# A change to a kernel

A Trainium2 kernel in raw Bass. Each change is traced through the code before it is run; then its result is given, and at the end why.

## The inputs

The reference program's inputs, by name, type and shape:

~~~text
x: float32 [4, 512, 256]
ctx_768: float32 [4, 512, 192]
L0_xattn_Wq: float32 [256, 1024]
L0_xattn_Wk: float32 [192, 1024]
L0_xattn_Wv: float32 [192, 1024]
L0_xattn_Wo: float32 [1024, 256]
L0_xattn_bo: float32 [256]
L0_xattn_q_down: float32 [256, 32]
L0_xattn_q_up: float32 [32, 1024]
L0_xattn_q_alpha: float32 [1]
L0_xattn_k_down: float32 [192, 32]
L0_xattn_k_up: float32 [32, 1024]
L0_xattn_k_alpha: float32 [1]
L0_xattn_v_down: float32 [192, 32]
L0_xattn_v_up: float32 [32, 1024]
L0_xattn_v_alpha: float32 [1]
L0_xattn_o_down: float32 [1024, 32]
L0_xattn_o_up: float32 [32, 256]
L0_xattn_o_alpha: float32 [1]
L0_xattn_Wk_ipa: float32 [192, 1024]
L0_xattn_Wv_ipa: float32 [192, 1024]
L0_ffn_wg1: float32 [256, 64]
L0_ffn_bg1: float32 [64]
L0_ffn_wg2: float32 [64, 8]
L0_ffn_w_in: float32 [8, 256, 512]
L0_ffn_w_out: float32 [8, 512, 256]
L1_xattn_Wq: float32 [256, 512]
L1_xattn_Wk: float32 [192, 512]
L1_xattn_Wv: float32 [192, 512]
L1_xattn_Wout: float32 [512, 256]
L1_xattn_bout: float32 [256]
L1_ffn_w_gate: float32 [1024, 256]
L1_ffn_w_up: float32 [1024, 256]
L1_ffn_w_down: float32 [256, 1024]
~~~

## The kernel

This version passes the check below. Parts that the changes do not touch are left out, as marked.

~~~python
from contextlib import ExitStack
import concourse.bass as bass
from concourse import mybir
F32 = mybir.dt.float32
FR = mybir.dt.float32r
BF16 = mybir.dt.bfloat16
F16 = mybir.dt.float16
I32 = mybir.dt.int32
U32 = mybir.dt.uint32
ALU = mybir.AluOpType
ACT = mybir.ActivationFunctionType
AX = mybir.AxisListType
P = 128
BANK = 512
B, N, D = 4, 512, 256
C = 192
CR = C // 2
QT = N // P
TILES = B * QT
KC = D // P
DH = 64
RANK = 32
EPS = 1e-5
SCALE = DH ** -0.5
IPA = 4
class Signal:
    def __init__(self, sem, per=1, by=None):
        self.sem, self.per, self.by = sem, per, by
# ... lines 29 to 34 left out
class Chain:
    def __init__(self, eng, sem, start=0):
        self.eng, self.sem, self.n = eng, sem, start
    def link(self, ins, by=0):
        self.n += 1
        ins.then_inc(self.sem, 1)
        self.eng.wait_ge(self.sem, self.n)
# ... lines 42 to 44 left out
def pool_copy(pool, out, in_, one):
    p, m, n = in_.shape
    return pool.tensor_tensor(out, in_, one[0:p, :].rearrange("p (a o) -> p a o", o=1).broadcast_to([p, m, n]), ALU.mult)
def layernorm_stats(nc, ctx, tag, X, stats):
# ... lines 49 to 52 left out
    def dve():
        v = nc.vector
        for t in range(TILES):
            last = v.bn_stats(st[:, t, :], X[:, t, :])
        ch = Chain(v, sem_chain)
        ch.link(last)
        for t in range(TILES):
            last = v.bn_aggr(mv[:, t, :], st[:, t, :])
        ch.link(last)
        v.tensor_scalar(ve[:, :], mv[:, :, 1], EPS, None, ALU.add).then_inc(sem_var, 1)
        v.wait_ge(sem_std, 1)
        ch.link(v.reciprocal(rstd[:, :], sd[:, :]))
        ch.link(v.tensor_tensor(tmp[:, :], rstd[:, :], rstd[:, :], ALU.mult))
        ch.link(v.tensor_tensor(sd[:, :], tmp[:, :], ve[:, :], ALU.mult))
        ch.link(v.tensor_scalar(tmp[:, :], sd[:, :], -0.5, 1.5, ALU.mult, ALU.add))
        ch.link(v.tensor_tensor(rstd[:, :], rstd[:, :], tmp[:, :], ALU.mult))
    def act():
        a = nc.scalar
# ... lines 71 to 84 stand in the diff
        order += [("i", 0)]
    OTB = OC // 4
    order += [("o", k) for k in range(OTB)]
    for qt in range(QT):
        if qt + 1 < QT:
            order += [("o", (qt + 1) * OTB + k) for k in range(OTB)]
        order += [("y", qt)]
# ... lines 92 to 95 left out
    with ctx:
        def sb(name, shape, dt):
            return ctx.enter_context(nc.sbuf_tensor(f"{tag}_{name}", shape, dt))
        signals = []
        def sem(name, per=1, by=None):
# ... lines 101 to 113 stand in the diff
        xn = sb("xn", [P, QT, D], F32)
        XT = [sb(f"XT{s}", [P, KC, N], FR) for s in "hl"]
        craw = raws[1][0:CR, 0:2 * N].rearrange("p (c n) -> p c n", n=N)
# ... lines 117 to 133 stand in the diff
            alpha = sb("alpha", [P, 4], F32)
            alr = sb("alr", [P, 4], F32)
            WI = O[0:CR, 0:2, :]
            WJ = O[0:CR, 2:4, :]
            ci = sb("ci", [CR, 2, B * IPA], F32)
            KF = sb("KF", [P, OC, B, IPA], F32)
            KI = sb("KI", [P, B, 2 * heads, IPA], FR)
            VB = raws[0][:, 0:B * VBC].rearrange("p (b n) -> p b n", n=VBC)
            VWO = sb("VWO", [DH, B, D], F32)
            SI = sb("SI", [P, (QT + 1) * heads, IPA], F32)
            mi = sb("mi", [P, QT * heads], F32)
            PIT = sb("PIT", [DH, N], F32)
        w_loaded = [sem(f"w{k}_loaded") for k in range(4)]
        small_loaded = sem("small_loaded")
        ipa_loaded = sem("ipa_loaded")
# ... lines 149 to 154 stand in the diff
        w_split = sem("w_split")
        alpha_ready = sem("alpha_ready")
# ... lines 157 to 163 stand in the diff
        xn_ready = sem("xn_ready", 1, "dve")
        ctx_hi = sem("ctx_hi", 1, "pool")
        ctx_split = sem("ctx_split", 1, "pool")
# ... lines 167 to 179 stand in the diff
        ipa_sub = sem("ipa_sub", 2, "dve")
        ipa_exp = sem("ipa_exp", 1, "act")
        ipa_p = sem("ipa_p", 3, "dve")
        x_done = sem("x_done", QT, "dve")
        ln_dve, ln_act = layernorm_stats(nc, ctx, tag, X, stats)
# ... lines 185 to 187 left out
        nlora = 4 if ipa else 0
        def wait(eng, s, b, k):
            eng.wait_ge(s.sem, s.at(b, k))
        block = ctx.enter_context(nc.Block())
        @block.sync
        def _(sp):
            start(sp, signals, "sp")
            if x_in is not None:
                sp.dma_start(X[:, :, :], x_in).then_inc(x_loaded.sem, 16)
            if ipa:
                sp.dma_start(downT[:, :, :], w["downT"]).then_inc(small_loaded.sem, 16)
                sp.dma_start(alpha[:, :], w["alpha"]).then_inc(small_loaded.sem, 16)
            sp.dma_start(bias[:, :], w["bias"]).then_inc(small_loaded.sem, 16)
            for k, name in enumerate(WNAMES):
# ... lines 202 to 206 left out
                if ipa:
                    if k >= 1:
                        sp.wait_ge(lora_ready.sem, k)
                    sp.dma_start(up[:, 0:(D if name == "o" else HD)], w["up"][name]).then_inc(w_loaded[k].sem, 16)
                if ipa and k == 0:
                    sp.dma_start(WI, w["k_ipa"]).then_inc(ipa_loaded.sem, 16)
                    sp.dma_start(WJ, w["v_ipa"]).then_inc(ipa_loaded.sem, 16)
                    for kc in range(2):
                        sp.dma_start(ci[:, kc, :].rearrange("p (b t) -> p b t", t=IPA),
                                     ctx_t[:, kc, :].rearrange("p (b n) -> p b n", n=N)[:, :, N - IPA:N]
                                     ).then_inc(ipa_loaded.sem, 16)
            sp.wait_ge(w_split.sem, 4)
            if ipa:
                sp.wait_ge(ipa_kvc.sem, 2)
            with sp.Fori(0, B) as b:
# ... lines 222 to 239 stand in the diff
                pool_copy(pool, CT[0][:, :, :], craw[:, :, :], stats["one"]).then_inc(ctx_hi.sem, 1)
# ... lines 241 to 251 stand in the diff
            mm = pe.matmul
            def three(out, lhs, rhs, first=True, last=True):
                mm(out, lhs[0], rhs[0], start=first, stop=False)
                mm(out, lhs[0], rhs[1], start=False, stop=False)
                return mm(out, lhs[1], rhs[0], start=False, stop=last)
            if ipa:
                for k, name in enumerate(WNAMES):
# ... lines 259 to 263 left out
                    for j in range(4):
                        bank = ps[:, 4 * (k % 2) + j, :]
                        if name == "o":
                            for i in range(2):
                                c = 2 * j + i
                                last = mm(bank[:, i * D:(i + 1) * D], downT[:, k, c * P:(c + 1) * P], up[:, 0:D],
# ... lines 270 to 284 left out
                for b in range(B):
                    for c in range(OC):
                        last = mm(ps[0:DH, b, 0:D], VB[:, b, c * DH:(c + 1) * DH], raw[1][:, c * D:(c + 1) * D],
                                  start=(c == 0), stop=(c == OC - 1))
                last.then_inc(ipa_vwo.sem, 1)
            pe.wait_ge(w_split.sem, 4)
            pe.wait_ge(prologue_done.sem, 1)
            with pe.Fori(0, B) as b:
                def bank(u):
                    wait(pe, pj_free, b, USE[u] - 1)
                    return ps[:, PJ_BANK + USE[u] % 2, :]
                def project(s, c):
                    W, X2, r = (WQ, XT, P) if s == "q" else (WK, CT, CR)
                    o = bank((s, c))
                    for kc in range(2):
                        last = three(o, [a[0:r, kc, c * P:(c + 1) * P] for a in W], [a[0:r, kc, :] for a in X2],
                                     kc == 0, kc == 1)
# ... lines 302 to 337 stand in the diff
                    o = bank(("x", kc))
                    for t in range(QT):
                        last = pe.transpose(o[:, t * P:(t + 1) * P], xn[:, t, kc * P:(kc + 1) * P], ident[:, :])
                    last.then_inc(pj_filled.sem, 1)
                wait(pe, ctx_split, b, 1)
                for kt in range(QT):
                    for half in range(HALVES):
                        o = bank(("v", kt * HALVES + half))
                        for kc in range(2):
                            last = three(o, [a[:, kc, kt * P:(kt + 1) * P] for a in CT],
                                         [a[:, kc, half * BANK:(half + 1) * BANK] for a in WV], kc == 0, kc == 1)
                        last.then_inc(pj_filled.sem, 1)
                wait(pe, pj_free, b, USE["x", KC - 1] + 1)
                project("q", 0)
                project("k", 0)
# ... lines 353 to 362 stand in the diff
                    wait(pe, ipa_p, b, 3)
                    o = bank(("i", 0))
                    for qt in range(QT):
                        last = pe.transpose(o[:, qt * P:(qt + 1) * P],
                                            SI[:, qt * heads:(qt + 2) * heads, :].rearrange("p h t -> p (h t)"),
                                            ident[:, :])
                    last.then_inc(pj_filled.sem, 1)
                wait(pe, o_ready, b, heads)
                def turn_out(qt):
                    for k in range(OTB):
                        o = bank(("o", qt * OTB + k))
                        for c in range(4):
                            last = pe.transpose(o[:, c * P:(c + 1) * P],
                                                O[:, qt, (4 * k + c) * P:(4 * k + c + 1) * P], ident[:, :])
                        last.then_inc(pj_filled.sem, 1)
                turn_out(0)
                for qt in range(QT):
# ... lines 380 to 382 left out
                    wait(pe, pj_free, b, USE["o", qt * OTB + OTB - 1] + 1)
# ... lines 384 to 391 left out
        def _(act):
            start(act, signals, "act")
            a = act
            def copy(out, in_, scale=1.0):
                return a.activation(out, in_, ACT.Copy, scale=scale)
            ln_act()
            a.wait_ge(small_loaded.sem, 48 if ipa else 16)
            if ipa:
                copy(alr[:, :], alpha[:, :], 1.0 / RANK).then_inc(alpha_ready.sem, 1)
            for k, name in enumerate(WNAMES):
                if ipa:
# ... lines 403 to 406 left out
                copy(split_of[name][0][:, :, :], raw[k % 2][0:r, :].rearrange("p (c n) -> p c n", c=split_of[name][0].shape[1])
                     ).then_inc(w_hi.sem, 1)
            if ipa:
                a.wait_ge(ipa_vwo.sem, 1)
                for b in range(B):
                    last = copy(VWO[:, b, :], ps[0:DH, b, 0:D])
                last.then_inc(ipa_kvc.sem, 1)
            with act.Fori(0, B) as b:
                def filled(u):
                    wait(a, pj_filled, b, USE[u] + 1)
# ... lines 417 to 430 stand in the diff
                    for half in range(HALVES):
                        n = BANK // DH
                        copy(VH[:, kt, half * n:(half + 1) * n, 0:DH],
# ... lines 434 to 450 stand in the diff
                    wait(a, ipa_sub, b, 2)
                    a.activation(SI[:, 0:QT * heads, :], SI[:, 0:QT * heads, :], ACT.Exp).then_inc(ipa_exp.sem, 1)
                def out_hi(qt):
                    if qt >= 2:
                        wait(a, pj_filled, b, USE["y", qt - 2] + 1)
                    for k in range(OTB):
                        copy(OT[0][qt % 2][:, 4 * k:4 * k + 4, :],
                             filled(("o", qt * OTB + k)).rearrange("p (c n) -> p c n", n=P)).then_inc(pj_hi.sem, 1)
                for qt in range(QT):
                    out_hi(qt)
        @block.vector
        def _(v):
            start(v, signals, "dve")
            chain = Chain(v, dve_chain.sem)
            if x_in is not None:
# ... lines 466 to 469 left out
            for k, name in enumerate(WNAMES):
# ... lines 471 to 478 left out
                hi, lo = split_of[name]
                v.tensor_tensor(lo[:, :, :].rearrange("p c n -> p (c n)"), raw[k % 2][0:r, :],
                                hi[:, :, :].bitcast(F32).rearrange("p c n -> p (c n)"), ALU.subtract).then_inc(w_split.sem, 1)
            if ipa:
# ... lines 483 to 486 left out
                for h in range(2):
                    r = slice(h * DH, (h + 1) * DH)
                    for b in range(B):
                        last = v.tensor_copy(
                            VB[r, b, 0:OC * (DH + 2 * IPA)].rearrange("p (c k) -> p c k", k=DH + 2 * IPA)[:, :, h * IPA:(h + 1) * IPA],
                            ps[r, 7, 0:OC * B * IPA].rearrange("p (c b t) -> p c b t", b=B, t=IPA)[:, :, b, :])
                last.then_inc(ipa_kvc.sem, 1)
                kf = KF[:, :, :, :].rearrange("p c b t -> p b c t")
                ki = KI[:, :, :, :].rearrange("p b (c h s) t -> p b c h s t", h=2, s=2)
                for h in range(2):
                    for d in range(2):
                        for b in range(B):
                            last = v.tensor_copy(ki[d * DH:(d + 1) * DH, b, :, h, 0, :], kf[h * DH:(h + 1) * DH, b, :, :])
                chain.link(last)
                kh = KI[:, :, :, :].bitcast(F32).rearrange("p b (c h s) t -> p b c h s t", h=2, s=2)
                for h in range(2):
                    for b in range(B):
                        r = slice(h * DH, (h + 1) * DH)
                        last = v.tensor_tensor(ki[r, b, :, h, 1, :], kf[r, b, :, :], kh[r, b, :, h, 0, :], ALU.subtract)
                chain.link(last)
                for h in range(2):
# ... lines 508 to 519 stand in the diff
                    wait(v, pj_hi, b, HI[u] + 1)
                    return ps[:, PJ_BANK + USE[u] % 2, :]
                def minus(out, in0, scale, in1):
# ... lines 523 to 537 stand in the diff
                    tile = bass.ds(b * QT + t, 1)
# ... lines 539 to 544 stand in the diff
                for kt in range(QT):
                    for half in range(HALVES):
                        n = BANK // DH
                        o = hi_done(("v", kt * HALVES + half)).rearrange("p (h d) -> p h d", d=DH)
                        v.tensor_tensor(VL[:, kt, half * n:(half + 1) * n, :], o,
                                        VH[:, kt, half * n:(half + 1) * n, 0:DH], ALU.subtract).then_inc(pj_free.sem, 1)
                heads_lo("q", 0)
                heads_lo("k", 0)
                def normalise(head):
                    wait(v, pv_done, b, 4 * head + 4)
                    o = ps[:, O_BANK + head % 2, 0:QT * (DH + 1)].rearrange("p (q e) -> p q e", e=DH + 1)
                    v.reciprocal(rz[:, head % 2, :], o[:, :, DH]).then_inc(o_rz.sem, 1)
                    wait(v, o_rz, b, head + 1)
                    v.tensor_tensor(O[:, :, head * DH:(head + 1) * DH], o[:, :, 0:DH],
# ... lines 559 to 581 stand in the diff
                    wait(v, ipa_exp, b, 1)
                    v.tensor_reduce(mi[:, :], SI[:, 0:QT * heads, :], AX.X, ALU.add).then_inc(ipa_p.sem, 1)
                    wait(v, ipa_p, b, 1)
                    v.reciprocal(mi[:, :], mi[:, :]).then_inc(ipa_p.sem, 1)
                    wait(v, ipa_p, b, 2)
                    v.tensor_tensor(SI[:, 0:QT * heads, :], SI[:, 0:QT * heads, :], bcast(mi[:, :], IPA), ALU.mult).then_inc(ipa_p.sem, 1)
                    wait(v, pj_filled, b, USE["i", 0] + 1)
                    v.tensor_copy(PIT[:, :], ps[0:DH, PJ_BANK + USE["i", 0] % 2, :]).then_inc(pj_free.sem, 1)
                def out_lo(qt):
                    for k in range(OTB):
                        u = ("o", qt * OTB + k)
                        v.tensor_tensor(OT[1][qt % 2][:, 4 * k:4 * k + 4, :],
                                        hi_done(u).rearrange("p (c n) -> p c n", n=P),
                                        OT[0][qt % 2][:, 4 * k:4 * k + 4, :].bitcast(F32),
                                        ALU.subtract).then_inc(pj_free.sem, 1)
                out_lo(0)
                for qt in range(QT):
                    if qt + 1 < QT:
                        out_lo(qt + 1)
                    wait(v, pj_filled, b, USE["y", qt] + 1)
                    tile = bass.ds(b * QT + qt, 1)
                    xt = X[:, tile, :].rearrange("p o n -> p (o n)")
                    v.tensor_tensor(xt, ps[:, PJ_BANK + USE["y", qt] % 2, 0:D], xt, ALU.add).then_inc(pj_free.sem, 1)
                    wait(v, pj_free, b, USE["y", qt] + 1)
                    v.tensor_tensor(xt, xt, bias[:, :], ALU.add).then_inc(x_done.sem, 1)
def mixture(nc, tag, X, ident, stats, w):
# ... lines 608 to 610 left out
    RING = 3
    ctx = ExitStack()
    with ctx:
        def sb(name, shape, dt):
            return ctx.enter_context(nc.sbuf_tensor(f"{tag}_{name}", shape, dt))
        signals = []
        def sem(name, per=1, by=None):
            signals.append(Signal(ctx.enter_context(nc.semaphore(f"{tag}_{name}")), per, by))
            return signals[-1]
        ps = ctx.enter_context(nc.psum_tensor(f"{tag}_ps", [P, 8, BANK], F32))
        IN_BANK, Y_BANK = 0, 4
        xn = sb("xn", [P, QT, D], F32)
        XT = [sb(f"XT{s}", [P, KC, TILES * P], FR) for s in "hl"]
        wg1 = sb("wg1", [P, KC, G], F32)
        WG = [sb(f"WG{s}", [P, KC, P], FR) for s in "hl"]
# ... lines 626 to 630 left out
        which = sb("which", [P, TILES, E], U32)
# ... lines 632 to 639 left out
        WI = [sb(f"WI{s}", [P, 2, KC, H], FR) for s in "hl"]
        WU = [sb(f"WU{s}", [P, 2, HC, D], FR) for s in "hl"]
        hf = sb("hf", [P, RING, N], F32)
        HT = [sb(f"HT{s}", [P, 2, HC, N], FR) for s in "hl"]
# ... lines 644 to 650 left out
        chain_sem = sem("chain")
# ... lines 652 to 668 left out
        def wait(eng, s, b, k):
            eng.wait_ge(s.sem, s.at(b, k))
# ... lines 671 to 687 left out
        def _(pool):
# ... lines 689 to 691 left out
            def split(j, turn):
                pool.wait_ge(w_loaded[j].sem, turn * 32 + 32)
                pool_copy(pool, WI[0][:, j, :, :], rin[:, j, :, :], stats["one"])
                pool_copy(pool, WU[0][:, j, :, :], rout[:, j, :, :], stats["one"]).then_inc(w_hi.sem, 1)
                pool.wait_ge(w_hi.sem, turn * 2 + j + 1)
                pool.tensor_tensor(WI[1][:, j, :, :], rin[:, j, :, :], WI[0][:, j, :, :].bitcast(F32), ALU.subtract)
                pool.tensor_tensor(WU[1][:, j, :, :], rout[:, j, :, :], WU[0][:, j, :, :].bitcast(F32),
                                   ALU.subtract).then_inc(w_split[j].sem, 1)
# ... lines 700 to 706 left out
        def _(pe):
            start(pe, signals, "pe")
            mm = pe.matmul
# ... lines 710 to 764 left out
        def _(a):
# ... lines 766 to 768 left out
            with a.Fori(0, B) as b:
                for kc in range(KC):
                    wait(a, xt_filled, b, kc + 1)
                    a.activation(XT[0][:, kc, bass.ds(b * N, N)], ps[:, kc, :], ACT.Copy).then_inc(xt_hi.sem, 1)
                wait(a, z_filled, b, 1)
                wait(a, l_filled, b, 0)
                a.activation(GT[:, :], ps[0:G, 2, :], ACT.Gelu, bias=bg1[:, :]).then_inc(g_ready.sem, 1)
            a.wait_ge(l_sub.sem, 1)
            a.activation(L[:, :, :], L[:, :, :], ACT.Exp).then_inc(l_exp.sem, 1)
            with a.Fori(0, E // 2) as e:
                for n in range(STEPS * HC):
                    s = n // HC
                    wait(a, in_filled, e, n + 1)
                    wait(a, h_split, e, n - RING + 1)
# ... lines 783 to 785 left out
                    a.activation(HT[0][:, s % 2, n % HC, :], ps[:, IN_BANK + n % 4, :], ACT.Gelu).then_inc(h_ready.sem, 1)
        @block.vector
        def _(v):
# ... lines 789 to 796 left out
            v.tensor_tensor(WG[1][:, :, 0:G], wg1[:, :, :], WG[0][:, :, 0:G].bitcast(F32),
                            ALU.subtract).then_inc(wg_split.sem, 1)
            with v.Fori(0, B) as b:
# ... lines 800 to 805 left out
                for kc in range(KC):
                    wait(v, xt_hi, b, kc + 1)
                    v.tensor_tensor(XT[1][:, kc, bass.ds(b * N, N)], ps[:, kc, :],
                                    XT[0][:, kc, bass.ds(b * N, N)].bitcast(F32), ALU.subtract).then_inc(xt_split.sem, 1)
                wait(v, l_filled, b, 1)
                v.tensor_copy(L[:, bass.ds(b * QT, QT), :].rearrange("p t e -> p (t e)"),
                              ps[:, 3, 0:QT * E]).then_inc(l_copied.sem, 1)
# ... lines 813 to 821 left out
            v.tensor_tensor(L[:, :, :], L[:, :, :], bcast(best[:, :, 0], E), ALU.subtract).then_inc(l_sub.sem, 1)
# ... lines 823 to 833 left out
            with v.Fori(0, E // 2) as e:
                def split(n):
                    wait(v, h_ready, e, n + 1)
                    s = n // HC
                    v.tensor_tensor(HT[1][:, s % 2, n % HC, :], hf[:, n % RING, :],
                                    HT[0][:, s % 2, n % HC, :].bitcast(F32), ALU.subtract).then_inc(h_split.sem, 1)
# ... lines 840 to 854 left out
def bit_ffn(nc, tag, X, ident, identb, stats, w, out):
# ... lines 856 to 861 left out
    with ctx:
        def sb(name, shape, dt):
            return ctx.enter_context(nc.sbuf_tensor(f"{tag}_{name}", shape, dt))
        signals = []
        def sem(name, per=1, by=None):
            signals.append(Signal(ctx.enter_context(nc.semaphore(f"{tag}_{name}")), per, by))
            return signals[-1]
        pg = ctx.enter_context(nc.psum_tensor(f"{tag}_pg", [P, 4, BANK], F32))
        pt = ctx.enter_context(nc.psum_tensor(f"{tag}_pt", [P, 2, 2 * BANK], BF16))
        py = ctx.enter_context(nc.psum_tensor(f"{tag}_py", [P, 2, BANK], F32))
# ... lines 872 to 890 left out
        chain_sem = sem("chain")
# ... lines 892 to 911 left out
        def wait(eng, s, b, k):
            eng.wait_ge(s.sem, s.at(b, k))
        block = ctx.enter_context(nc.Block())
        @block.sync
        def _(sp):
# ... lines 917 to 919 left out
            with sp.Fori(0, B) as b:
                for t in range(QT):
                    tile = bass.ds(b * QT + t, 1)
                    wait(sp, x_added, b, t + 1)
                    sp.dma_start(out[:, tile, :], X[:, tile, :]).then_inc(stored.sem, 16)
            sp.wait_ge(stored.sem, 16 * TILES)
        @block.tensor
        def _(pe):
            start(pe, signals, "pe")
            mm = pe.matmul
            pe.wait_ge(ones_ready.sem, 1)
            pe.wait_ge(sums_ready.sem, 1)
            mm(py[:, 0, 0:4], ones[:, :], wsum[:, :], start=True, stop=True).then_inc(sums_filled.sem, 1)
# ... lines 933 to 995 left out
        def _(v):
# ... lines 997 to 1018 left out
            with v.Fori(0, B) as b:
                done = [0]
                def link(ins):
                    done[0] += 1
                    ins.then_inc(turn_chain.sem, 1)
                    wait(v, turn_chain, b, done[0])
                def quantise_x(t):
# ... lines 1026 to 1037 left out
                    v.tensor_scalar(xq[:, q, :], xn[:, q, :], MAGIC, None, ALU.subtract).then_inc(xq_ready.sem, 1)
# ... lines 1039 to 1050 left out
                def quantise_h(t):
# ... lines 1052 to 1055 left out
                    v.tensor_scalar(hq[:, q, :], hs[:, q, :], MAGIC, MAGIC, ALU.add,
                                    ALU.subtract).then_inc(hq_ready.sem, 1)
# ... lines 1058 to 1070 left out
def network(nc, a, out):
    with ExitStack() as ctx:
        def sb(name, shape, dt):
            return ctx.enter_context(nc.sbuf_tensor(name, shape, dt))
        X = sb("X", [P, TILES, D], F32)
        ident = sb("ident", [P, P], F32)
        identb = sb("identb", [P, P], BF16)
        stats = {
# ... lines 1079 to 1081 left out
            "one": sb("one", [P, 1], F32),
# ... lines 1083 to 1085 left out
        with nc.Block() as block:
            @block.gpsimd
            def _(pool):
                pool.memset(stats["one"][:, :], 1.0)
                pool.memset(ident[:, :], 0.0).then_inc(ident_cleared, 1)
                pool.wait_ge(ident_cleared, 1)
                pool.affine_select(out=ident[:, :], in_=ident[:, :], compare_op=ALU.not_equal, fill=1.0, base=0,
                                   pattern=[[-1, P]], channel_multiplier=1).then_inc(ident_set, 1)
                pool.wait_ge(ident_set, 1)
                pool.tensor_copy(identb[:, :], ident[:, :])
        tiles = "(t p) d -> p t d"
# ... lines 1097 to 1103 stand in the diff
            "k_ipa": chunks(a["L0_xattn_Wk_ipa"], CR), "v_ipa": chunks(a["L0_xattn_Wv_ipa"], CR),
        }, ctx_t, heads=16, ipa=True, x_in=a["x"].rearrange(tiles, p=P))
        mixture(nc, "M", X, ident, stats, {
            "wg1": chunks(a["L0_ffn_wg1"], P), "wg2": a["L0_ffn_wg2"], "bg1": a["bg1"],
# ... lines 1108 to 1114 stand in the diff
        bit_ffn(nc, "F", X, ident, identb, stats, {
            "gate": chunks(a["gateT"], P), "up": chunks(a["upT"], P), "down": chunks(a["downwT"], P),
        }, out.rearrange(tiles, p=P))
def kernel(**inputs):
# ... lines 1119 to 1127 left out
    a["x"] = i["x"].reshape(B * N, D)
    a["ctxT"] = i["ctx_768"].reshape(B * N, C).T
# ... lines 1130 to 1149 left out
~~~

## The check

Each version is built for the chip and then run in the instruction-level simulator with its race detector on. The run must end, and the outputs must be finite and agree with the reference within bounds. A version can fail by a data race, a semaphore race, a deadlock, NaN or inf, wrong values, a read of memory that it has not written, or a refusal by the build. The simulator fills memory that was never written with NaN and refuses most reads of bytes that still belong to an earlier tile.

## Change 1, to the kernel above

~~~diff
--- before.py
+++ after.py
@@ -71,14 +71,18 @@
         a.wait_ge(sem_var, 1)
         a.activation(sd[:, :], ve[:, :], ACT.Sqrt).then_inc(sem_std, 1)
     return dve, act
-def attention(nc, tag, X, ident, stats, w, ctx_t, heads, ipa, x_in=None):
+def attention(nc, tag, X, ident, identb, stats, w, ctx_t, heads, ipa, x_in=None):
     HD = heads * DH
     PAIRS = heads // 2
     OC = HD // P
     HALVES = HD // BANK
     T = heads * QT
     KEYS = N - IPA if ipa else N
-    LAG_T, LAG_SPLIT, LAG_PV, RING = 2, 3, 4, 3
+    LAG, LAG_PV, RING, PRING, SLOTS = 6, 9, 3, 4, 3
+    def s_use(g):
+        return g + max(0, g - 1) // 4
+    def row_use(head):
+        return 5 * head + 5
     order = [("x", k) for k in range(KC)] + [("v", k) for k in range(QT * HALVES)]
     order += [(s, c) for c in range(PAIRS) for s in "qk"]
     if ipa:
@@ -101,13 +105,13 @@
             signals.append(Signal(ctx.enter_context(nc.semaphore(f"{tag}_{name}")), per, by))
             return signals[-1]
         ps = ctx.enter_context(nc.psum_tensor(f"{tag}_ps", [P, 8, BANK], F32))
-        S_BANK, PT_BANK, O_BANK, PJ_BANK = 0, 2, 4, 6
+        S_BANK, ST_BANK, O_BANK, PJ_BANK = 0, 2, 4, 6
         WQ = [sb(f"WQ{s}", [P, KC, HD], FR) for s in "hl"]
         WK = [sb(f"WK{s}", [CR, 2, HD], FR) for s in "hl"]
         WV = [sb(f"WV{s}", [CR, 2, HD], FR) for s in "hl"]
         WO = [sb(f"WO{s}", [P, OC, D], FR) for s in "hl"]
         VBC = (OC + 1) * DH
-        RAW = max(2 * HD, RING * N, B * VBC if ipa else 0)
+        RAW = max(2 * HD, 4 * N, B * VBC if ipa else 0)
         raws = [sb(f"raw{s}", [P, RAW], F32) for s in "01"]
         raw = [r[:, 0:2 * HD] for r in raws]
         bias = sb("bias", [P, D], F32)
@@ -117,17 +121,21 @@
         CT = [sb(f"CT{s}", [CR, 2, N], FR) for s in "hl"]
         VH = sb("VH", [P, QT, heads, DH + 1], BF16)
         VL = sb("VL", [P, QT, heads, DH], F16)
-        QQ = sb("QQ", [P, 2, 2, N], FR)
-        KK = sb("KK", [P, 2, 4, N], FR)
+        QQ = sb("QQ", [P, SLOTS, 2, N], FR)
+        KH = sb("KH", [P, SLOTS, 2, N], FR)
+        KS = raws[1][:, 2 * N:4 * N].bitcast(FR).rearrange("p (c n) -> p c n", n=N)
         pr = raws[0][:, 0:RING * N].rearrange("p (r n) -> p r n", n=N)
-        PH = sb("PH", [P, RING, N], F16)
-        PL = sb("PL", [P, RING, N], F16)
-        nm = sb("negmax", [P, 4], F32)
+        PH = sb("PH", [P, PRING, N], F16)
+        PL = sb("PL", [P, PRING, N], F16)
+        nm = sb("negmax", [P, 8], F32)
+        nms = sb("negmax_split", [P, 2, QT, 2], BF16)
         rz = sb("rz", [P, 2, QT], F32)
         O = sb("O", [P, QT, HD], F32)
-        OTodd = [sb(f"OT{s}", [P, OC * P], FR) for s in "hl"]
+        OTodd = [sb(f"OT{s}", [P, max(OC * P, 2 * N)], FR) for s in "hl"]
+        QM = OTodd[0][:, 0:2 * N].rearrange("p (h n) -> p h n", n=N)
+        KM = OTodd[1][:, 0:2 * N].rearrange("p (h n) -> p h n", n=N)
         OT = [[XT[s][:, :, :].rearrange("p k n -> p (k n)")[:, 0:OC * P].rearrange("p (c n) -> p c n", n=P),
-               OTodd[s][:, :].rearrange("p (c n) -> p c n", n=P)] for s in range(2)]
+               OTodd[s][:, 0:OC * P].rearrange("p (c n) -> p c n", n=P)] for s in range(2)]
         if ipa:
             downT = O[CR:P, :, :]
             up = xn[CR:P, :, :].rearrange("p t n -> p (t n)")
@@ -149,6 +157,8 @@
         x_loaded = sem("x_loaded")
         ctx_loaded = sem("ctx_loaded", 16, "sp")
         k_doubled = sem("k_doubled", 32 * PAIRS, "sp")
+        m_loaded = sem("m_loaded", 32 * heads, "sp")
+        km_rows = sem("km_rows", 2, "dve")
         lora_ready = sem("lora_ready")
         w_ready = sem("w_ready")
         w_hi = sem("w_hi")
@@ -157,7 +167,6 @@
         cleared = sem("cleared")
         ipa_kv = sem("ipa_kv")
         ipa_kvc = sem("ipa_kvc")
-        ipa_k_ready = sem("ipa_k_ready")
         ipa_vwo = sem("ipa_vwo")
         prologue_done = sem("prologue_done")
         dve_chain = sem("dve_chain")
@@ -167,13 +176,12 @@
         pj_filled = sem("pj_filled", len(order), "pe")
         pj_hi = sem("pj_hi", len(split), "act")
         pj_free = sem("pj_free", len(order), "dve")
-        ipa_cols = sem("ipa_cols", PAIRS, "pool")
-        s_filled = sem("s_filled", T, "pe")
-        max_ready = sem("max_ready", T, "dve")
+        s_filled = sem("s_filled", 5 * heads, "pe")
+        s_read = sem("s_read", 5 * heads, "dve")
+        nm_split = sem("nm_split", 2 * heads, "dve")
+        st_filled = sem("st_filled", T, "pe")
         p_ready = sem("p_ready", T, "act")
-        pt_filled = sem("pt_filled", T, "pe")
-        ph_ready = sem("ph_ready", T, "act")
-        pl_ready = sem("pl_ready", T, "dve")
+        pl_ready = sem("pl_ready", T, "pool")
         pv_done = sem("pv_done", T, "pe")
         o_rz = sem("o_rz", heads, "dve")
         o_ready = sem("o_ready", heads, "dve")
@@ -222,18 +230,21 @@
                 wait(sp, ctx_split, b, 0)
                 sp.dma_start(craw[:, :, :], ctx_t[:, :, bass.ds(b * N, N)]).then_inc(ctx_loaded.sem, 16)
                 for c in range(PAIRS):
-                    q = c % 2
                     wait(sp, pj_free, b, USE["k", c] + 1)
-                    sp.dma_start(KK[DH:P, q, 0:2, 0:KEYS].bitcast(F32), KK[0:DH, q, 0:2, 0:KEYS].bitcast(F32)).then_inc(k_doubled.sem, 16)
-                    sp.dma_start(KK[0:DH, q, 2:4, 0:KEYS].bitcast(F32), KK[DH:P, q, 2:4, 0:KEYS].bitcast(F32)).then_inc(k_doubled.sem, 16)
+                    slot = c % SLOTS
+                    sp.dma_start(KH[DH:P, slot, 0, :].bitcast(F32), KH[0:DH, slot, 0, :].bitcast(F32)).then_inc(k_doubled.sem, 16)
+                    sp.dma_start(KH[0:DH, slot, 1, :].bitcast(F32), KH[DH:P, slot, 1, :].bitcast(F32)).then_inc(k_doubled.sem, 16)
+                    for h in range(2):
+                        wait(sp, st_filled, b, 8 * (c - 1) + 4 * (h + 1))
+                        r = slice(h * DH, (h + 1) * DH)
+                        sp.dma_start(QM[r, h, :].bitcast(F32), QQ[r, slot, h, :].bitcast(F32)).then_inc(m_loaded.sem, 16)
+                        sp.dma_start(KM[r, h, :].bitcast(F32), KS[r, c % 2, :].bitcast(F32)).then_inc(m_loaded.sem, 16)
         @block.gpsimd
         def _(pool):
             start(pool, signals, "pool")
             pool.memset(VH[:, :, :, DH:DH + 1], 1.0).then_inc(cleared.sem, 1)
             if ipa:
                 pool.memset(SI[:, QT * heads:(QT + 1) * heads, :], 0.0).then_inc(cleared.sem, 1)
-            if ipa:
-                pool.wait_ge(ipa_k_ready.sem, 1)
             with pool.Fori(0, B) as b:
                 wait(pool, ctx_loaded, b, 16)
                 wait(pool, pj_filled, b, 0)
@@ -241,11 +252,11 @@
                 wait(pool, ctx_hi, b, 1)
                 pool.tensor_tensor(CT[1][:, :, :], craw[:, :, :], CT[0][:, :, :].bitcast(F32),
                                    ALU.subtract).then_inc(ctx_split.sem, 1)
-                if ipa:
-                    for c in range(PAIRS):
-                        wait(pool, s_filled, b, 8 * (c - 1))
-                        ki = KI[:, bass.ds(b, 1), 4 * c:4 * c + 4, :].rearrange("p o k t -> p (o k) t").bitcast(F32)
-                        pool_copy(pool, KK[:, c % 2, :, KEYS:N], ki, stats["one"]).then_inc(ipa_cols.sem, 1)
+                for k in range(T):
+                    wait(pool, p_ready, b, k + 1)
+                    rows_k = P - (N - KEYS) if k % 4 == 3 else P
+                    pool.tensor_tensor(PL[0:rows_k, k % PRING, :], pr[0:rows_k, k % RING, :], PH[0:rows_k, k % PRING, :],
+                                       ALU.subtract).then_inc(pl_ready.sem, 1)
         @block.tensor
         def _(pe):
             start(pe, signals, "pe")
@@ -302,36 +313,50 @@
                     last.then_inc(pj_filled.sem, 1)
                 def scores(g):
                     c, h, qt = g // 8, g // 4 % 2, g % 4
-                    q = c % 2
                     if g % 8 == 0:
                         wait(pe, pj_free, b, USE["k", c] + 1)
                         wait(pe, k_doubled, b, 32 * (c + 1))
-                        if ipa:
-                            wait(pe, ipa_cols, b, c + 1)
-                    wait(pe, p_ready, b, g - 1)
-                    for i in range(2):
-                        last = mm(ps[:, S_BANK + g % 2, :], QQ[:, q, h, qt * P:(qt + 1) * P], KK[:, q, 2 * h + i, :],
-                                  start=(i == 0), stop=(i == 1))
+                    wait(pe, s_read, b, s_use(g) - 1)
+                    o = ps[:, S_BANK + s_use(g) % 2, :]
+                    q = QQ[:, c % SLOTS, h, qt * P:(qt + 1) * P]
+                    last = mm(o[:, 0:KEYS], q, KH[:, c % SLOTS, h, 0:KEYS], start=True, stop=True)
+                    if ipa:
+                        for i in range(2):
+                            last = mm(o[:, KEYS:N], q, KI[:, bass.ds(b, 1), 4 * c + 2 * h + i, :].rearrange("p o t -> p (o t)"),
+                                      start=(i == 0), stop=(i == 1))
                     last.then_inc(s_filled.sem, 1)
-                def turn_probs(g):
-                    wait(pe, p_ready, b, g + 1)
-                    wait(pe, pl_ready, b, g - 1)
-                    for c in range(4):
-                        last = pe.transpose(ps[:, PT_BANK + g % 2, c * P:(c + 1) * P],
-                                            pr[:, g % RING, c * P:(c + 1) * P], ident[:, :])
-                    last.then_inc(pt_filled.sem, 1)
-                def weigh(g):
-                    head, qt = g // 4, g % 4
-                    wait(pe, pl_ready, b, g + 1)
-                    if qt == 0:
+                def max_row(head):
+                    wait(pe, nm_split, b, 2 * head + 2)
+                    wait(pe, s_read, b, row_use(head) - 1)
+                    for qt in range(QT):
+                        last = mm(ps[0:2, S_BANK + row_use(head) % 2, qt * P:(qt + 1) * P], nms[:, head % 2, qt, :],
+                                  identb[:, :], start=True, stop=True)
+                    last.then_inc(s_filled.sem, 1)
+                def scores_t(k):
+                    head, kt = k // 4, k % 4
+                    c, h = head // 2, head % 2
+                    if kt == 0:
+                        wait(pe, m_loaded, b, 32 * (head + 1))
+                        wait(pe, km_rows, b, 2)
+                        wait(pe, s_read, b, row_use(head) + 1)
+                    wait(pe, p_ready, b, k - 1)
+                    o = ps[:, ST_BANK + k % 2, :]
+                    keys = slice(kt * P, (kt + 1) * P)
+                    mm(o, KH[:, c % SLOTS, h, keys], QQ[:, c % SLOTS, h, :], start=True, stop=False)
+                    mm(o, KM[:, h, keys], QM[:, h, :], start=False, stop=True).then_inc(st_filled.sem, 1)
+                def weigh(k):
+                    head, kt = k // 4, k % 4
+                    wait(pe, pl_ready, b, k + 1)
+                    if kt == 0:
                         wait(pe, o_ready, b, head - 1)
-                    o = ps[:, O_BANK + head % 2, qt * (DH + 1):(qt + 1) * (DH + 1)]
-                    for c in range(4):
-                        hi = PH[:, g % RING, c * P:(c + 1) * P]
-                        mm(o, hi, VH[:, c, head, :], start=(c == 0), stop=False)
-                        mm(o[:, 0:DH], hi, VL[:, c, head, :], start=False, stop=False)
-                        last = mm(o[:, 0:DH], PL[:, g % RING, c * P:(c + 1) * P], VH[:, c, head, 0:DH],
-                                  start=False, stop=(c == 3))
+                    r = slice(0, P - (N - KEYS) if kt == 3 else P)
+                    for qt in range(QT):
+                        o = ps[:, O_BANK + head % 2, qt * (DH + 1):(qt + 1) * (DH + 1)]
+                        hi = PH[r, k % PRING, qt * P:(qt + 1) * P]
+                        mm(o, hi, VH[r, kt, head, :], start=(kt == 0 and qt == 0), stop=False)
+                        mm(o[:, 0:DH], hi, VL[r, kt, head, :], start=False, stop=False)
+                        last = mm(o[:, 0:DH], PL[r, k % PRING, qt * P:(qt + 1) * P], VH[r, kt, head, 0:DH],
+                                  start=False, stop=(kt == 3 and qt == 3))
                     last.then_inc(pv_done.sem, 1)
                 wait(pe, xn_ready, b, 1)
                 for kc in range(KC):
@@ -353,10 +378,12 @@
                 for g in range(T + LAG_PV):
                     if g < T:
                         scores(g)
-                    if LAG_T <= g < T + LAG_T:
-                        turn_probs(g - LAG_T)
+                    if LAG <= g < T + LAG:
+                        scores_t(g - LAG)
                     if g >= LAG_PV:
                         weigh(g - LAG_PV)
+                    if g % 4 == 0 and 4 <= g <= T:
+                        max_row(g // 4 - 1)
                     if g % 8 in (1, 3) and g // 8 + 1 < PAIRS:
                         project("q" if g % 8 == 1 else "k", g // 8 + 1)
                 if ipa:
@@ -417,14 +444,14 @@
                     return ps[:, PJ_BANK + USE[u] % 2, :]
                 def heads_hi(s, c):
                     o = filled((s, c))
-                    q = c % 2
-                    wait(a, s_filled, b, 8 * (c - 1))
+                    slot = c % SLOTS
+                    wait(a, st_filled, b, 8 * (c - SLOTS + 1))
                     if s == "q":
-                        copy(QQ[0:DH, q, 0, :], o[0:DH, :], SCALE)
-                        copy(QQ[DH:P, q, 1, :], o[DH:P, :], SCALE).then_inc(pj_hi.sem, 1)
+                        copy(QQ[0:DH, slot, 0, :], o[0:DH, :], SCALE)
+                        copy(QQ[DH:P, slot, 1, :], o[DH:P, :], SCALE).then_inc(pj_hi.sem, 1)
                     else:
-                        copy(KK[0:DH, q, 0, 0:KEYS], o[0:DH, 0:KEYS])
-                        copy(KK[DH:P, q, 2, 0:KEYS], o[DH:P, 0:KEYS]).then_inc(pj_hi.sem, 1)
+                        copy(KH[0:DH, slot, 0, :], o[0:DH, :])
+                        copy(KH[DH:P, slot, 1, :], o[DH:P, :]).then_inc(pj_hi.sem, 1)
                 for kc in range(KC):
                     copy(XT[0][:, kc, :], filled(("x", kc))).then_inc(pj_hi.sem, 1)
                 for kt in range(QT):
@@ -434,17 +461,16 @@
                              filled(("v", kt * HALVES + half)).rearrange("p (h d) -> p h d", d=DH)).then_inc(pj_hi.sem, 1)
                 heads_hi("q", 0)
                 heads_hi("k", 0)
-                for g in range(T + LAG_SPLIT):
-                    if g >= LAG_SPLIT:
-                        k = g - LAG_SPLIT
-                        wait(a, pt_filled, b, k + 1)
-                        wait(a, pv_done, b, k - RING + 1)
-                        copy(PH[:, k % RING, :], ps[:, PT_BANK + k % 2, :]).then_inc(ph_ready.sem, 1)
-                    if g < T:
-                        wait(a, max_ready, b, g + 1)
-                        wait(a, pt_filled, b, g - RING + 1)
-                        a.activation(pr[:, g % RING, 0:KEYS], ps[:, S_BANK + g % 2, 0:KEYS], ACT.Exp,
-                                     bias=nm[:, g % 4:g % 4 + 1]).then_inc(p_ready.sem, 1)
+                for g in range(T + LAG):
+                    if g >= LAG:
+                        k = g - LAG
+                        rows_k = P - (N - KEYS) if k % 4 == 3 else P
+                        wait(a, st_filled, b, k + 1)
+                        wait(a, pv_done, b, k - PRING + 1)
+                        wait(a, pl_ready, b, k - RING + 1)
+                        o = ps[0:rows_k, ST_BANK + k % 2, :]
+                        a.activation(PH[0:rows_k, k % PRING, :], o, ACT.Exp)
+                        a.activation(pr[0:rows_k, k % RING, :], o, ACT.Exp).then_inc(p_ready.sem, 1)
                     if g % 8 in (2, 4) and g // 8 + 1 < PAIRS:
                         heads_hi("q" if g % 8 == 2 else "k", g // 8 + 1)
                 if ipa:
@@ -508,12 +534,11 @@
                     for b in range(B):
                         r, d = slice(h * DH, (h + 1) * DH), slice((1 - h) * DH, (2 - h) * DH)
                         last = v.tensor_copy(ki[d, b, :, h, 1, :], kh[r, b, :, h, 1, :])
-                last.then_inc(ipa_k_ready.sem, 1)
+                chain.link(last)
                 v.wait_ge(ipa_kvc.sem, 2)
-                chain.link(v.memset(pr[:, :, KEYS:N], 0.0))
             v.wait_ge(small_loaded.sem, 48 if ipa else 16)
             v.wait_ge(cleared.sem, 2 if ipa else 1)
-            v.memset(nm[:, :], 0.0).then_inc(prologue_done.sem, 1)
+            v.memset(QM[:, :, :].bitcast(F32), 0.0).then_inc(prologue_done.sem, 1)
             v.wait_ge(prologue_done.sem, 1)
             with v.Fori(0, B) as b:
                 def hi_done(u):
@@ -523,15 +548,15 @@
                     return v.scalar_tensor_tensor(out=out, in0=in0, scalar=scale, in1=in1, op0=ALU.mult, op1=ALU.subtract)
                 def heads_lo(s, c):
                     o = hi_done((s, c))
-                    q = c % 2
+                    slot = c % SLOTS
                     if s == "q":
-                        minus(QQ[DH:P, q, 0, :], o[0:DH, :], SCALE, QQ[0:DH, q, 0, :].bitcast(F32))
-                        last = minus(QQ[0:DH, q, 1, :], o[DH:P, :], SCALE, QQ[DH:P, q, 1, :].bitcast(F32))
+                        minus(QQ[DH:P, slot, 0, :], o[0:DH, :], SCALE, QQ[0:DH, slot, 0, :].bitcast(F32))
+                        last = minus(QQ[0:DH, slot, 1, :], o[DH:P, :], SCALE, QQ[DH:P, slot, 1, :].bitcast(F32))
                     else:
-                        v.tensor_tensor(KK[0:DH, q, 1, 0:KEYS], o[0:DH, 0:KEYS], KK[0:DH, q, 0, 0:KEYS].bitcast(F32),
-                                        ALU.subtract)
-                        last = v.tensor_tensor(KK[DH:P, q, 3, 0:KEYS], o[DH:P, 0:KEYS],
-                                               KK[DH:P, q, 2, 0:KEYS].bitcast(F32), ALU.subtract)
+                        wait(v, m_loaded, b, 64 * (c - 1))
+                        for h in range(2):
+                            r = slice(h * DH, (h + 1) * DH)
+                            last = v.tensor_tensor(KS[r, c % 2, :], o[r, :], KH[r, slot, h, :].bitcast(F32), ALU.subtract)
                     last.then_inc(pj_free.sem, 1)
                 wait(v, x_done, b, 0)
                 for t in range(QT):
@@ -539,6 +564,13 @@
                     last = v.tensor_scalar(xn[:, t, :], X[:, tile, :].rearrange("p o n -> p (o n)"),
                                            stats["mv"][:, tile, 0], stats["rstd"][:, tile], ALU.subtract, ALU.mult)
                 last.then_inc(xn_ready.sem, 1)
+                for h in range(2):
+                    last = v.memset(KM[(1 - h) * DH:(2 - h) * DH, h, :].bitcast(F32), 0.0)
+                last.then_inc(km_rows.sem, 1)
+                wait(v, km_rows, b, 1)
+                for h in range(2):
+                    last = v.memset(KM[(1 - h) * DH:(1 - h) * DH + 2, h, :].bitcast(F32), 1.0)
+                last.then_inc(km_rows.sem, 1)
                 for kc in range(KC):
                     o = hi_done(("x", kc))
                     v.tensor_tensor(XT[1][:, kc, :], o, XT[0][:, kc, :].bitcast(F32), ALU.subtract).then_inc(pj_free.sem, 1)
@@ -559,23 +591,32 @@
                                     bcast(rz[:, head % 2, :], DH), ALU.mult).then_inc(o_ready.sem, 1)
                 for g in range(T + LAG_PV + 1):
                     if g < T:
-                        wait(v, s_filled, b, g + 1)
+                        use = s_use(g)
+                        wait(v, s_filled, b, use + 1)
+                        o = ps[:, S_BANK + use % 2, :]
                         if ipa:
-                            v.tensor_copy(SI[:, (g % 4) * heads + g // 4, :], ps[:, S_BANK + g % 2, KEYS:N])
-                        wait(v, p_ready, b, g - 3)
-                        v.tensor_reduce(nm[:, g % 4:g % 4 + 1], ps[:, S_BANK + g % 2, 0:KEYS], AX.X, ALU.max,
-                                        negate=True).then_inc(max_ready.sem, 1)
-                    if LAG_SPLIT <= g < T + LAG_SPLIT:
-                        k = g - LAG_SPLIT
-                        wait(v, ph_ready, b, k + 1)
-                        v.tensor_tensor(PL[:, k % RING, :], ps[:, PT_BANK + k % 2, :], PH[:, k % RING, :],
-                                        ALU.subtract).then_inc(pl_ready.sem, 1)
+                            v.tensor_copy(SI[:, (g % 4) * heads + g // 4, :], o[:, KEYS:N])
+                        v.tensor_reduce(nm[:, g % 8:g % 8 + 1], o[:, 0:KEYS], AX.X, ALU.max,
+                                        negate=True).then_inc(s_read.sem, 1)
+                    if g % 4 == 0 and 4 <= g <= T:
+                        head = g // 4 - 1
+                        wait(v, s_filled, b, row_use(head) + 1)
+                        wait(v, st_filled, b, 4 * (head - 1))
+                        r = (1 - head % 2) * DH
+                        v.tensor_copy(QM[r:r + 2, head % 2, :], ps[0:2, S_BANK + row_use(head) % 2, :]).then_inc(s_read.sem, 1)
+                    if g % 4 == 3 and g < T:
+                        head = g // 4
+                        m = nm[:, 4 * (head % 2):4 * (head % 2) + 4]
+                        wait(v, s_read, b, s_use(g) + 1)
+                        v.tensor_copy(nms[:, head % 2, :, 0], m).then_inc(nm_split.sem, 1)
+                        wait(v, nm_split, b, 2 * head + 1)
+                        v.tensor_tensor(nms[:, head % 2, :, 1], m, nms[:, head % 2, :, 0], ALU.subtract).then_inc(nm_split.sem, 1)
                     if g % 8 in (2, 4) and g // 8 + 1 < PAIRS:
                         heads_lo("q" if g % 8 == 2 else "k", g // 8 + 1)
                     if g >= LAG_PV + 4 and (g - LAG_PV) % 4 == 0:
                         normalise((g - LAG_PV) // 4 - 1)
                 if ipa:
-                    wait(v, max_ready, b, T)
+                    wait(v, s_read, b, 5 * heads)
                     v.tensor_reduce(mi[:, :], SI[:, 0:QT * heads, :], AX.X, ALU.max).then_inc(ipa_sub.sem, 1)
                     wait(v, ipa_sub, b, 1)
                     v.tensor_tensor(SI[:, 0:QT * heads, :], SI[:, 0:QT * heads, :], bcast(mi[:, :], IPA), ALU.subtract).then_inc(ipa_sub.sem, 1)
@@ -1097,7 +1138,7 @@
         def chunks(w, p):
             return w.rearrange("(c p) n -> p c n", p=p)
         ctx_t = chunks(a["ctxT"], CR)
-        attention(nc, "A", X, ident, stats, {
+        attention(nc, "A", X, ident, identb, stats, {
             "q": chunks(a["L0_xattn_Wq"], P), "k": chunks(a["L0_xattn_Wk"], CR), "v": chunks(a["L0_xattn_Wv"], CR),
             "o": chunks(a["L0_xattn_Wo"], P), "bias": a["bo"], "alpha": a["alpha"], "downT": a["downT"],
             "up": {s: a[f"L0_xattn_{s}_up"] for s in "qkvo"},
@@ -1108,7 +1149,7 @@
             "w_in": a["L0_ffn_w_in"].rearrange("e (c p) n -> e p c n", p=P),
             "w_out": a["L0_ffn_w_out"].rearrange("e (c p) n -> e p c n", p=P),
         })
-        attention(nc, "C", X, ident, stats, {
+        attention(nc, "C", X, ident, identb, stats, {
             "q": chunks(a["L1_xattn_Wq"], P), "k": chunks(a["L1_xattn_Wk"], CR), "v": chunks(a["L1_xattn_Wv"], CR),
             "o": chunks(a["L1_xattn_Wout"], P), "bias": a["bout"],
         }, ctx_t, heads=8, ipa=False)
~~~

### Trace

1. The hunks in order.
- Constants: `LAG, LAG_PV, RING, PRING, SLOTS = 6, 9, 3, 4, 3`, plus the numbering functions `s_use(g)` and `row_use(head)`.
- Allocation: `PT_BANK` becomes `ST_BANK` (banks 2, 3). RAW is at least 4N. QQ and KH have three slots. KS lies in raws[1] columns 2N:4N. PH and PL have four slots. nm has 8 columns. nms is new, in BF16. QM and KM are views of OTodd.
- Semaphores: m_loaded, km_rows, s_read, nm_split and st_filled are new. s_filled has period `5 * heads`. ipa_cols, max_ready, pt_filled, ph_ready and ipa_k_ready go.
- SP: KH doubling, then the QM and KM copies. Pool: PL subtraction. PE: scores, max_row, scores_t, weigh. ACT: heads_hi and two Exp per tile.
- DVE: QM clear, heads_lo, KM rows, maximum reduction, row copy, bf16 split. Callers pass identb.

2. Aliased space. craw takes raws[1] columns 0:2N and KS takes 2N:4N; RAW is at least 4N, so they are disjoint. QM and KM each need 2N = 1024 columns, and `max(OC * P, 2 * N)` gives 1024 for heads=16 and for heads=8. The layout closes.

3. Are all rows of KM and QM written before scores_t? For h=0, SP writes rows 0:64 of both. DVE zeroes KM rows 64:128, waits `km_rows, b, 1`, and sets rows 64:66 to 1.0. QM is cleared in the prologue by `v.memset(QM[:, :, :].bitcast(F32), 0.0)`, and rows 64:66 receive the two pieces of the negated maximum. In a later b, QM's other 62 rows hold old OT values, which are finite and meet zero rows of KM. No NaN comes from there.

4. Reuse of those buffers. The SP copies for pair c, half h wait for st_filled 8(c-1)+4(h+1), which for head = 2c+h is 4(head-1), the end of head-2. The DVE row copy waits for the same number. KS slot c%2 is rewritten after m_loaded 64(c-1), when the copies of pairs up to c-2 have landed; per pair there are four copies of 16, and 32 per head, which agrees with the period. These numbers fit.

5. QQ and KH slots. heads_hi waits for st_filled 8(c-2), the end of pair c-3, which used the same slot. The doubling DMA follows pj_free of k, hence follows that wait. Good.

6. P ring. ACT writing tile k waits for pv_done k-3 (four PH slots, so tile k-4 is done) and pl_ready k-2 (three pr slots, so tile k-3 is done). Pool writes PL after p_ready k+1. The ST bank k%2 is refilled after p_ready k-1, that is, after tile k-2 was read. All covered. In this loop Pool touches pr, PH and PL only, all SBUF, as the Trainium skill's PSUM page requires.

7. weigh's accumulation: `start=(kt == 0 and qt == 0)` only. Does a missing start on qt=1..3 leave stale sums? The Trainium skill (PSUM) states that the first matmul clears the bits of the whole 2 KiB bank over the quadrants it writes, so the later disjoint columns find clear bits and overwrite. Output covers all 128 partitions. Closed.

8. Operands of max_row: nms [128, 2] and identb [128, 128], both BF16, K = 128, output ps[0:2, 128 columns] in one bank. Legal. nms pieces are split after `wait(v, s_read, b, s_use(g) + 1)` and read after nm_split 2·head+2.

9. S-bank numbering, first trips, by PE's issue order. scores(0..4) are fills 0..4; `s_use` gives 0, 1, 2, 3, 4. At g=4 max_row(0) is fill 5, and row_use(0) = 5. scores(5..8): s_use = 6, 7, 8, 9. max_row(1) at g=8 is fill 10 and row_use(1) = 10. Agreement.

10. Middle trip, heads=16, T=64. scores(32): 32 + 31//4 = 39; row_use(7) = 40, scores(33) = 33 + 8 = 41. Agreement. Waits such as `wait(pe, s_read, b, s_use(g) - 1)` require the fill two before to have been read, right for two banks.

11. Last trip. scores(60): 60 + 59//4 = 74; row_use(14) = 75; scores(61..63) = 76, 77, 78. Then g=64 = T: `if g < T` skips scores, but `4 <= g <= T` lets max_row(15) run. It is the 80th fill, index 79. row_use(15) = 5·15+5 = 80. Every other row was preceded by scores(4·head+4); the last is not. So the number is one too high. Does anything clamp it? `return 5 * head + 5` does not.

12. Follow it. PE in max_row(15) waits for s_read 79: 64 reduces plus 15 row copies make 79, so it goes on and s_filled rises to 80 for this b. DVE at g=64 runs `wait(v, s_filled, b, row_use(head) + 1)`, i.e. 81. The period is `5 * heads` = 80, and this turn of PE has issued all 80 fills. The 81st increment would be scores(0) of the next b.

13. Can PE reach it? At g=66 it issues scores_t(60), whose kt == 0 branch is `wait(pe, s_read, b, row_use(head) + 1)`, again 81. s_read stands at 79, since the next increment is the DVE copy that is itself blocked. DVE is the only incrementer of s_read and PE of s_filled. Each waits for the other. `Signal.at` is in the lines left out, but wherever its base lies, k=81 exceeds the 80 increments of a turn and both engines are stuck inside it.

14. Earlier stalls that could come first? scores(8(c+1)) needs k_doubled of pair c+1, which SP issues after st_filled 8c; PE issues that fill at g=8c+5. scores_t(8c) at g=8c+6 follows max_row(2c) at g=8c+4. heads_lo of k for c+1 needs m_loaded 64c, from earlier pairs. None blocks. Nothing found in steps 2 to 8 races or yields NaN before g=64.

15. Weighing: the stop at the last head of the first batch of the first attention is certain on every schedule, since it is a count that its only source cannot deliver. No earlier fault was found. The expected failure is a hang, with DVE waiting for s_filled 81 and PE for s_read 81.

Verdict before the run: it deadlocks (chance of passing: 3 in 100).

### Result

The version failed with a semaphore race.

~~~text
SemaphoreRace: PE (I-9740) waits for semaphore $111 A_m_loaded >= 33, which can be met by SP (I-126) (incremented it to 17), SP (I-127) (incremented it to 33) and also by SP (I-129) (incremented it to 49), SP (I-130) (incremented it to 65): on hardware the wait may pass after either.
~~~

## Trying a fix

PE (I-9740) wants A_m_loaded at 33: both copies of head 0, I-126 and I-127. SP's wait for head n is st_filled 4(n-1), hence -4 and 0 for pair 0, so I-129 and I-130 of head 1 leave unordered and may supply a missing 16 of head 0. The lines `wait(sp, st_filled, b, 8 * (c - 1) + 4 * (h + 1))` and `32 * (head + 1)` disagree this way at every head. SP must await all earlier m_loaded counts before each new pair of copies; that one place also protects DVE's wait `64 * (c - 1)`. Separately, steps 11 to 13 hold: no scores fill precedes the last max_row, so its number is `5 * heads - 1`, while `return 5 * head + 5` asks for a fill that never comes. Capping row_use mends every use.

~~~diff
--- before.py
+++ after.py
@@ -83,5 +83,5 @@
         return g + max(0, g - 1) // 4
     def row_use(head):
-        return 5 * head + 5
+        return min(5 * head + 5, 5 * heads - 1)
     order = [("x", k) for k in range(KC)] + [("v", k) for k in range(QT * HALVES)]
     order += [(s, c) for c in range(PAIRS) for s in "qk"]
@@ -237,4 +237,5 @@
                     for h in range(2):
                         wait(sp, st_filled, b, 8 * (c - 1) + 4 * (h + 1))
+                        wait(sp, m_loaded, b, 32 * (2 * c + h))
                         r = slice(h * DH, (h + 1) * DH)
                         sp.dma_start(QM[r, h, :].bitcast(F32), QQ[r, slot, h, :].bitcast(F32)).then_inc(m_loaded.sem, 16)
~~~

Each head's copies now follow the full count of all earlier copies, so an uncounted increment is ordered after the counted ones, across turns too. The new wait needs only DMAs that SP already issued, so it adds no cycle. The last row becomes fill 79 for 16 heads and 39 for 8, matching both periods and the bank parity. The remaining risk is a fault not yet reached in the later turns or in the numerics of the transposed scores. Chance of passing: 76 in 100.

The patched version passed the check.

The race and the stop are gone in the simulator; the version was not run on a chip, and neither hunk was tested alone. It cures the race, giving up the overlap of neighbouring heads' copies. "At every head" is too wide: a turn's last head, for one, is safe, as the next copies follow the next turn's first projection of k, which PE issues after its wait for that head. How a wait's count is moved from turn to turn stands in `Signal.at`, which is left out, so what the try says across turns rests on lines not shown. "No scores fill precedes the last max_row" is false: scores(61..63) do; scores(64) is missing.

## Why change 1 failed

The rule is the message's and the Trainium skill's DMA page's: DMAs in flight on one semaphore can reach a count before an earlier one has landed. A chip could read stale QM or KM rows. Before the change `m_loaded` did not exist, and `k_doubled` was protected by the projection order. For the second fault: a wait must not ask for an increment that its source can make only after that wait has passed.

The trace in hindsight. Step 4 went wrong at "32 per head, which agrees with the period": it checked totals and the period, and assumed that a count names which copies landed. Comparison with `k_doubled` would have shown the difference: pair c+1's doubling waits for pj_free of a projection that PE issues after its wait for `32 * (c + 1)`.

Step 14's "Nothing found in steps 2 to 8 races" falls with it, and step 15's "No earlier fault was found" too.

The deadlock of steps 11 to 13 follows from the printed lines, but it never showed in a run: the race came first, and the patched version no longer has it.

To carry over. When a change adds DMAs to one semaphore, put the first trip's numbers into the issuer's wait and list every copy that can be in flight at each waiter; an intermediate total is safe only if later copies cannot start before the copies it counts have landed, or before the wait has passed.
